# A change to a kernel

A Trainium2 kernel in Tile for eight cores. Each change is traced through the code before it is run; then its result is given, and at the end why.

## The inputs

From the reference program:

~~~python
kernel_name = 'mk_seq_preln_d2_jaxref_r4_a160ed'
~~~

The reference program's inputs, by name, type and shape, before any split over the cores:

~~~text
L0_attn_x: bfloat16 [2, 2048, 256]
L0_attn_Wqkv: bfloat16 [768, 256]
L0_attn_Wproj: bfloat16 [256, 256]
L0_attn_bproj: bfloat16 [256]
L0_ffn_gate_w: bfloat16 [8, 256]
L0_ffn_w1: bfloat16 [8, 256, 256]
L0_ffn_w3: bfloat16 [8, 256, 256]
L0_ffn_w2: bfloat16 [8, 256, 256]
L1_attn_Wq: bfloat16 [256, 256]
L1_attn_Wk: bfloat16 [256, 256]
L1_attn_Wv: bfloat16 [256, 256]
L1_attn_Wo: bfloat16 [256, 256]
L1_ffn_centroid: bfloat16 [8, 256]
L1_ffn_Wg: bfloat16 [8, 256, 684]
L1_ffn_bg: bfloat16 [8, 684]
L1_ffn_W1: bfloat16 [8, 256, 684]
L1_ffn_b1: bfloat16 [8, 684]
L1_ffn_W2: bfloat16 [8, 684, 256]
L1_ffn_b2: bfloat16 [8, 256]
~~~

## The kernel

This version passes the check below. Parts that the changes do not touch are left out, as marked.

~~~python
import math
import ml_dtypes
import numpy as np
from concourse import mybir
BF = mybir.dt.bfloat16
F32 = mybir.dt.float32
U32 = mybir.dt.uint32
AF = mybir.ActivationFunctionType
OP = mybir.AluOpType
AX = mybir.AxisListType
ALL = [list(range(8))]
CORES = ("core_a", "core_b", "hbm")
def input_shard_spec():
    return {
        "L0_attn_x": (None, CORES, None),
        "L0_ffn_w1": (CORES, None, None),
        "L0_ffn_w3": (CORES, None, None),
        "L0_ffn_w2": (CORES, None, None),
        "L1_attn_Wq": (CORES, None),
        "L1_attn_Wk": (CORES, None),
        "L1_attn_Wv": (CORES, None),
        "L1_attn_Wo": (CORES, None),
    }
def _consts():
    r = np.arange(128)
    ident = np.eye(128)
    same = (r[:, None] // 16) == (r[None, :] // 16)
# ... lines 28 to 34 left out
    iota = np.tile(np.arange(8.0)[None, :], (128, 1))
# ... lines 36 to 40 left out
def kernel(tc, ins, outs):
    nc = tc.nc
    V, S, G, T, Y = nc.vector, nc.scalar, nc.gpsimd, nc.tensor, nc.sync
# ... lines 44 to 48 left out
    with ExitStack() as es:
        cp = es.enter_context(tc.sbuf_pool(name="const", bufs=1))
        sp = es.enter_context(tc.sbuf_pool(name="small", bufs=3))
        wp = es.enter_context(tc.sbuf_pool(name="work0", bufs=1))
# ... lines 53 to 55 left out
        ET = mybir.EngineType
        es.enter_context(tc.manual_schedule(engines={ET.PE, ET.Activation, ET.DVE, ET.Pool}))
        rot = [0]
        def pm(shape, dt, name):
            rot[0] = (rot[0] + 1) % 3
            return px(shape, dt, name) if rot[0] == 2 else pg(shape, dt, name)
        def pg(shape, dt, name):
            return pp.tile(shape, dt, name=name, tag="gu", bufs=2)
        def px(shape, dt, name):
            return pp.tile(shape, dt, name=name, tag="x", bufs=1)
        def psc(shape, dt, name):
            return pp.tile(shape, dt, name=name, tag="sc", bufs=2)
        xin = l0.tile([128, 4, 256], BF, name="xin")
        Y.dma_start(out=xin[:], in_=ins["L0_attn_x"].rearrange("b (i p) d -> p (b i) d", p=128))
        cb = cp.tile([128, 264], BF, name="cb")
        S.dma_start(out=cb[:], in_=cb_d[:, :])
        rows = l0.tile([1, 256], BF, name="rows")
        S.dma_start(out=rows[:], in_=ins["L0_attn_bproj"][:].rearrange("(o d) -> o d", o=1))
        wl = l0.tile([128, 3, 2, 256], BF, name="wl")
        wqkv = l0.tile([128, 6, 256], BF, name="wqkv", tag="wqkv")
        cf = cp.tile([128, cf_np.shape[1]], F32, name="cf")
# ... lines 77 to 81 left out
        wa = l0.tile([128, 256], BF, name="wa")
        for m, nm in enumerate(("Wq", "Wk", "Wv", "Wo")):
            Y.dma_start(out=wa[32 * m:32 * m + 32, :], in_=ins["L1_attn_" + nm][:, :])
        wpr = l0.tile([128, 2, 256], BF, name="wpr")
        Y.dma_start(out=wpr[:], in_=ins["L0_attn_Wproj"].rearrange("(c p) d -> p c d", p=128))
        gc = cp.tile([16, 256], BF, name="gc")
        Y.dma_start(out=gc[0:8, :], in_=ins["L0_ffn_gate_w"][:, :])
        Y.dma_start(out=gc[8:16, :], in_=ins["L1_ffn_centroid"][:, :])
        brow = cp.tile([128, 128], BF, name="brow")
# ... lines 91 to 94 left out
        b2r = cp.tile([8, 256], BF, name="b2r")
# ... lines 96 to 106 left out
        onesb = cp.tile([1, 128], BF, name="onesb")
        V.memset(onesb[:], 1.0)
        vext = l0.tile([128, 4, 2, 129], BF, name="vext")
        V.memset(vext[:, :, :, 128:129], 1.0)
        vmes, kmes, kall, vall = [], [], [], []
        for b in range(2):
            vmes.append(cp.tile([128, 2, 16, 17], BF, name=f"vme{b}"))
            kmes.append([cp.tile([128, 256], BF, name=f"kme0{g}") for g in range(2)] if b == 0 else [cp.tile([128, 512], BF, name="kme1")])
            kall.append([cp.tile([128, 8, 256], BF, name=f"ka0{g}") for g in range(2)] if b == 0 else [cp.tile([128, 8, 512], BF, name="ka1")])
            vall.append(cp.tile([128, 8, 544], BF, name=f"va{b}"))
            V.memset(vmes[b][:, :, :, 16:17], 1.0)
        def keys(b, g):
            return kall[0][g][:] if b == 0 else kall[1][0][:].rearrange("p r (g t) -> p r g t", g=2)[:, :, g]
        wg = cp.tile([128, 2, 43 * 128], BF, name="wg")
        wu = cp.tile([128, 2, 43 * 128], BF, name="wu")
        def load_gu():
            for c in range(2):
                for w, nm in ((wg, "L1_ffn_Wg"), (wu, "L1_ffn_W1")):
                    for h in range(2):
                        Y.dma_start(out=w[:, c, h * 2736:(h + 1) * 2736].rearrange("p (e h) -> p e h", e=4),
                                    in_=ins[nm][4 * h:4 * h + 4, c * 128:(c + 1) * 128, :].rearrange("e p h -> p e h"))
        span = [(684 * e // 128, (684 * e + 683) // 128) for e in range(8)]
        need = [b // 4 for _, b in span]
        last_q = (43 - 1) // 4
        x1 = cp.tile([128, 4, 256], F32, name="x1")
        x2 = cp.tile([128, 4, 256], F32, name="x2")
        neglead, lead1 = cf[:, 181:182], cf[:, 182:183]
        EPS = 1e-6
        def ln(src, n, tag):
            st = sp.tile([128, n, 6], F32, name="st", tag="st" + tag)
            mv = sp.tile([128, n, 2], F32, name="mv", tag="mv" + tag)
            for t in range(n):
                V.bn_stats(st[:, t], src(t))
            for t in range(n):
                V.bn_aggr(mv[:, t], st[:, t])
            rs = sp.tile([128, n], F32, name="rs", tag="rs" + tag)
            ve = sp.tile([128, n], F32, name="ve", tag="ve" + tag)
            V.tensor_scalar(ve[:], mv[:, :, 1], 1e-5, None, op0=OP.add)
            G.tensor_tensor(rs[:], ve[:], eneg[:, :n], op=OP.pow)
            return mv, rs
        def pw(src, n, tag):
            o = sp.tile([128, n], F32, name="pw", tag="pw" + tag)
            G.tensor_tensor(o[:], src, epos[:, :n], op=OP.pow)
            return o
        def top2(lg, tag):
            m8 = sp.tile([128, 8], F32, name="m8", tag="m8" + tag)
            i8 = sp.tile([128, 8], U32, name="i8", tag="i8" + tag)
            f8 = sp.tile([128, 2], F32, name="f8", tag="f8" + tag)
            V.max(m8[:], lg)
            V.max_index(i8[:], m8[:], lg)
            V.tensor_copy(f8[:], i8[:, 0:2])
            return m8, f8
        def weights(dst, f8, th, half):
            w01 = sp.tile([128, 2], F32, name="w01", tag="w01")
            V.tensor_scalar(w01[:, 0:1], th[:], 0.5 * half, 0.5 * half, op0=OP.mult, op1=OP.add)
            V.tensor_scalar(w01[:, 1:2], th[:], -0.5 * half, 0.5 * half, op0=OP.mult, op1=OP.add)
            t1 = sp.tile([128, 8], F32, name="t1", tag="t1")
            t2 = sp.tile([128, 8], F32, name="t2", tag="t2")
            V.tensor_scalar(t1[:], iota8, f8[:, 0:1], w01[:, 0:1], op0=OP.is_equal, op1=OP.mult)
            V.tensor_scalar(t2[:], iota8, f8[:, 1:2], w01[:, 1:2], op0=OP.is_equal, op1=OP.mult)
            V.tensor_add(dst, t1[:], t2[:])
        def bcast(dst, src):
            with tc.collective(replica_groups=ALL, shared_outs=[dst[:]], sems=1) as cc:
                (r0,) = cc.sems
                n = cc.remote_dma_broadcast_einops(dst[:], src, remote_sem=r0, repeat="R p f -> S p R f")
                cc.wait_inc(r0, n, acquire=[dst[:]])
        wqkvT = l0.tile([128, 2, 768], BF, name="wqkvT")
        xnTs = [l0.tile([128, 2, 256], BF, name=f"xnT{b}") for b in range(2)]
        wmA = l0.tile([128, 1024], BF, name="wmA")
        wmB = l0.tile([128, 768], BF, name="wmB")
        wallA = cp.tile([128, 8, 1024], BF, name="wallA", tag="wallA")
        wallB = cp.tile([128, 8, 768], BF, name="wallB", tag="wallB")
# ... lines 179 to 186 left out
        xn = l0.tile([128, 4, 256], BF, name="xn")
# ... lines 188 to 206 left out
        phk = l0.tile([128, 4, 256], BF, name="phk")
        kvs = l0.tile([128, 4, 17], F32, name="kvs")
        kva = l0.tile([128, 8, 68], F32, name="kva")
# ... lines 210 to 217 left out
        qT = l0.tile([128, 2, 512], BF, name="qT")
        eq = l0.tile([128, 2, 512], BF, name="eq", tag="wqkv")
# ... lines 220 to 226 left out
        for b in range(2):
            kvp = kvps[b]
            ek = l0.tile([128, 2, 256], BF, name="ek", bufs=2)
# ... lines 230 to 234 left out
        for b in range(2):
# ... lines 236 to 240 left out
            km = l0.tile([128, 2, 8, 16], BF, name="km", bufs=2)
# ... lines 242 to 252 left out
        bbs = l0.tile([128, 256], BF, name="bbs")
# ... lines 254 to 266 left out
        wprT = l0.tile([128, 2, 256], BF, name="wprT")
# ... lines 268 to 272 left out
        gcT = cp.tile([128, 2, 16], BF, name="gcT")
# ... lines 274 to 277 left out
        kvr = l0.tile([128, 4, 17], F32, name="kvr")
        V.tensor_reduce(kvr[:].rearrange("p a b -> p (a b)"), kva[:].rearrange("p r f -> p f r"), axis=AX.X, op=OP.add)
        kvbd = l0.tile([128, 4, 8, 17], BF, name="kvbd")
# ... lines 281 to 283 left out
        def out0(b):
# ... lines 285 to 291 left out
            den = sp.tile([128, 2, 16], F32, name="den")
            V.tensor_scalar(den[:], o17[:, :, :, 16], 1e-6, None, op0=OP.add)
            V.reciprocal(den[:], den[:])
            oa = l0.tile([128, 2, 16, 16], BF, name="oa", bufs=2)
# ... lines 296 to 302 left out
            oT = l0.tile([128, 2, 2, 128], BF, name="oT", bufs=2)
# ... lines 304 to 306 left out
            for i in range(2):
                for c in range(2):
                    T.matmul(pj[:, i], oT[:, i, c], wprT[:, c], start=(c == 0), stop=(c == 1))
            V.tensor_add(x1[:, 2 * b:2 * b + 2], pj[:], x1[:, 2 * b:2 * b + 2])
            yield
        we0 = cp.tile([128, 4, 8], F32, name="we0")
        x2Ts = {}
        def moe0_head(b):
            mv, rs = ln(lambda t: x1[:, 2 * b + t], 2, "b")
            yield
            xms = []
            for i in range(2):
                xm = wp.tile([128, 256], BF, name="xm", bufs=2)
                xms.append(xm)
                V.tensor_scalar(xm[:], x1[:, 2 * b + i], mv[:, i, 0:1], rs[:, i:i + 1], op0=OP.subtract, op1=OP.mult)
            yield
            x2T = wp.tile([128, 2, 256], BF, name="x2T", bufs=2)
            x2Ts[b] = x2T
            tpm = pm([128, 2, 256], BF, "tpm")
            for i in range(2):
                for c in range(2):
                    T.transpose(tpm[:, c, i * 128:(i + 1) * 128], xms[i][:, c * 128:(c + 1) * 128], ident)
            S.copy(x2T[:], tpm[:])
            yield
        def moe0_route(b):
# ... lines 332 to 338 left out
            m8 = sp.tile([128, 2, 8], F32, name="rm8")
            i8 = sp.tile([128, 2, 8], U32, name="ri8")
            f8 = sp.tile([128, 2, 2], F32, name="rf8")
            dif = sp.tile([128, 2], F32, name="rdif")
# ... lines 343 to 349 left out
            th = sp.tile([128, 2], F32, name="rth")
            S.activation(th[:], dif[:], AF.Tanh, scale=0.5)
            yield
            w = sp.tile([128, 2, 2], F32, name="rw")
            V.tensor_scalar(w[:, 0], th[:], 0.5 * half, 0.5 * half, op0=OP.mult, op1=OP.add)
            V.tensor_scalar(w[:, 1], th[:], -0.5 * half, 0.5 * half, op0=OP.mult, op1=OP.add)
            tk = sp.tile([128, 2, 2, 8], F32, name="rtk")
# ... lines 357 to 361 left out
        def moe0_gu(b, e, defer=False):
# ... lines 363 to 368 left out
            sg = l0.tile([128, 2, 256], BF, name="sg", bufs=2)
            S.activation(sg[:], gu[:, 0], AF.Silu)
            def product():
                hh = wp.tile([128, 2, 256], BF, name="hh", bufs=3)
                V.tensor_mul(hh[:], sg[:], gu[:, 1])
                return hh
            return product if defer else product()
        def moe0_dn(b, e, hh, alloc):
            dp = alloc([128, 2, 256], F32, "dp")
            for i in range(2):
                for f in range(2):
                    T.matmul(dp[:, i], hh[:, f, i * 128:(i + 1) * 128], wallB[:, e, f * 256:(f + 1) * 256], start=(f == 0), stop=(f == 1))
            if alloc is not px and (b == 1 or e < 6):
                ys = l0.tile([128, 2, 256], BF, name="ys", bufs=2)
                for i in range(2):
                    S.mul(ys[:, i], dp[:, i], we0[:, 2 * b + i, e:e + 1])
                G.tensor_add(x1[:, 2 * b:2 * b + 2], x1[:, 2 * b:2 * b + 2], ys[:])
                return
            for i in range(2):
                t = 2 * b + i
                V.scalar_tensor_tensor(x1[:, t], dp[:, i], we0[:, t, e:e + 1], x1[:, t], op0=OP.mult, op1=OP.add)
        EARLY = 3
        def moe0_late(b):
            x2T = x2Ts[b]
            prev = None
            for e in range(EARLY, 8):
                gu = []
                for k in range(2):
                    gp = pg([128, 2, 256], F32, "g0")
                    for f in range(2):
                        for c in range(2):
                            T.matmul(gp[:, f], wallA[:, e, k * 512 + c * 256 + f * 128:k * 512 + c * 256 + f * 128 + 128], x2T[:, c], start=(c == 0), stop=(c == 1))
                    gu.append(gp)
                    if k == 0:
                        th = wp.tile([128, 2, 256], BF, name="th0", bufs=2)
                        S.activation(th[:], gp[:], AF.Tanh, scale=0.5)
                        yield
                ga = wp.tile([128, 2, 256], BF, name="ga0", bufs=2)
                V.scalar_tensor_tensor(ga[:], th[:], 1.0, gu[0][:], op0=OP.add, op1=OP.mult)
                hh = wp.tile([128, 2, 256], BF, name="hh", bufs=3)
                V.scalar_tensor_tensor(hh[:], ga[:], 0.5, gu[1][:], op0=OP.mult, op1=OP.mult)
                if prev is not None:
                    moe0_dn(b, e - 1, prev, px)
                prev = hh
                yield
            yield
            moe0_dn(b, 7, prev, px)
            yield
        waT = cp.tile([128, 2, 4, 256], BF, name="waT")
        qpad = cp.tile([128, 2, 2, 4, 256], BF, name="qpad")
        qss = []
        qwait = [False]
        def prep(b):
            st = sp.tile([128, 2, 6], F32, name="pst")
            mv = sp.tile([128, 2, 2], F32, name="pmv")
            for i in range(2):
                V.bn_stats(st[:, i], x1[:, 2 * b + i])
            for i in range(2):
                V.bn_aggr(mv[:, i], st[:, i])
            rs = sp.tile([128, 2], F32, name="prs")
            V.tensor_scalar(rs[:], mv[:, :, 1], 1e-5, None, op0=OP.add)
# ... lines 430 to 432 left out
            spt = wp.tile([128, 2, 256], F32, name="spt", bufs=1)
            ss = sp.tile([128, 2], F32, name="ss")
            sqj = wp.tile([128, 256], BF, name="sqj", bufs=1)
# ... lines 436 to 443 left out
            rt3 = sp.tile([128, 3, 2], F32, name="rt3")
# ... lines 445 to 452 left out
            z = sp.tile([128, 2], F32, name="z")
            w_ = sp.tile([128, 2], F32, name="w_")
            V.tensor_scalar(z[:], rt3[:, 0], 1.0 + EPS, None, op0=OP.max)
            V.tensor_add(w_[:], z[:], rt3[:, 1])
            lnw = sp.tile([128, 2], F32, name="lnw")
            d0 = sp.tile([128, 2], F32, name="d0")
            dn = sp.tile([128, 2], F32, name="dn")
# ... lines 460 to 466 left out
            fv = sp.tile([128, 2], F32, name="fv")
            V.scalar_tensor_tensor(fv[:], lnw[:], 0.001, dn[:], op0=OP.max, op1=OP.mult)
            vb = wp.tile([128, 2, 256], BF, name="vb")
# ... lines 470 to 473 left out
            vT = wp.tile([128, 2, 256], BF, name="vT")
# ... lines 475 to 480 left out
            def projmm(which):
                pr = pm([128, 2, 256], F32, "pr")
                for g in range(2):
                    for c in range(2):
                        T.matmul(pr[:, g], waT[:, c, which, g * 128:(g + 1) * 128], vT[:, c], start=(c == 0), stop=(c == 1))
                return pr
            def proj(which, pr=None):
                cl = wp.tile([128, 2, 256], BF, name="cl", bufs=2)
                pr = pr or projmm(which)
                V.tensor_scalar(cl[:], pr[:], lo5, hi5, op0=OP.max, op1=OP.min)
                sq = wp.tile([128, 2, 256], BF, name="sq", bufs=2)
                V.tensor_mul(sq[:], cl[:], cl[:])
                return cl, sq
            def vproj():
                vp = pm([128, 2, 256], F32, "vp")
                for i in range(2):
                    for c in range(2):
                        T.matmul(vp[:, i], vT[:, c, i * 128:(i + 1) * 128], waT[:, c, 2], start=(c == 0), stop=(c == 1))
                return vp
            def vfin(vp, cpy):
                cpy(vmes[b][:, :, :, 0:16], vp[:].rearrange("p i (h m) -> p i h m", h=16))
                bcast(vall[b], vmes[b][:].rearrange("p a b c -> p (a b c)"))
            qs = wp.tile([128, 2, 256], BF, name="qs", bufs=2)
            qss.append(qs)
            if b == 0:
                def mm(dst, which, g):
                    for c in range(2):
                        T.matmul(dst, waT[:, c, which, g * 128:(g + 1) * 128], vT[:, c], start=(c == 0), stop=(c == 1))
                def clip(pr, shape, tags):
                    cl = wp.tile(shape, BF, name="clh", tag=tags[0], bufs=2)
                    V.tensor_scalar(cl[:], pr[:], lo5, hi5, op0=OP.max, op1=OP.min)
                    sq = wp.tile(shape, BF, name="sqh", tag=tags[1], bufs=2)
                    return cl, sq
                def lead(sq, shape, alloc, tag):
                    sm = alloc(shape, F32, "sm")
                    T.matmul(sm[:], bsum, sq[:], start=True, stop=True)
                    x0 = wp.tile(shape, BF, name="x0h", tag=tag, bufs=2)
                    S.activation(x0[:], sm[:], AF.Sqrt, bias=xb1)
                    return x0
                def kfin(g, x0, cl):
                    V.scalar_tensor_tensor(kmes[0][g][:], x0, neglead, cl, op0=OP.mult, op1=OP.add)
                    bcast(kall[0][g], kmes[0][g][:])
                def qfin(g, x0, cl):
                    V.scalar_tensor_tensor(qs[:, g], x0, lead1, cl, op0=OP.mult, op1=OP.add)
                    for p_ in range(4):
                        V.tensor_scalar(qpad[:, 0, g, p_], qs[:, g], par[p_], None, op0=OP.mult)
# ... lines 527 to 546 left out
                qfin(1, xx[:, 1], c1[:, 1])
                return
            xe = wp.tile([128, 2, 2, 8, 16], BF, name="xe", bufs=1)
            V.memset(xe[:], 0.0)
            def roots(sq, sign):
                sm = px([128, 2, 2, 8], F32, "smt")
                for i in range(2):
                    for g in range(2):
                        T.matmul(sm[:, i, g], sq[:, g, i * 128:(i + 1) * 128], hsum, start=True, stop=True)
                yield
                sr = sp.tile([128, 32], F32, name="sr")
                V.tensor_scalar(sr[:], sm[:].rearrange("p a b c -> p (a b c)"), 1.0 + EPS, None, op0=OP.add)
                yield
                for k in range(4):
                    G.tensor_tensor(sr[:, 8 * k:8 * k + 8], sr[:, 8 * k:8 * k + 8], epos[:, 0:1].to_broadcast([128, 8]), op=OP.pow)
                    yield
                    if sign > 0:
                        yield
                yield
                V.tensor_scalar(xe[:, :, :, :, 0], sr[:].rearrange("p (a b c) -> p a b c", a=2, b=2), sign, None, op0=OP.mult)
                yield
                xt = px([128, 2, 256], BF, "xt")
                for i in range(2):
                    for g in range(2):
                        T.transpose(xt[:, g, i * 128:(i + 1) * 128], xe[:, i, g].rearrange("p h m -> p (h m)"), ident)
                roots_out.append(xt)
            roots_out = []
            clk, sqk = proj(1)
            yield
            vp = vproj()
            yield
            vfin(vp, V.tensor_copy)
            yield
            clq, sqq = proj(0)
            yield
            yield from roots(sqk, -1.0)
            V.tensor_add(kmes[1][0][:].rearrange("p (a b) -> p a b", a=2), roots_out[0][:], clk[:])
            bcast(kall[1][0], kmes[1][0][:])
            qwait[0] = True
            yield
            qwait[0] = False
            yield from roots(sqq, 1.0)
            V.tensor_add(qs[:], roots_out[1][:], clq[:])
            yield
            for p_ in range(4):
                V.tensor_scalar(qpad[:, b, :, p_], qs[:], par[p_], None, op0=OP.mult)
            yield
        def drain(it):
            for _ in it:
                pass
        def chain(*its):
            for it in its:
                yield from it
        bcol = cp.tile([128, 2, 43], BF, name="bcol")
        bcolf = cp.tile([128, 2, 43], F32, name="bcolf")
        csqb = cp.tile([128, 8], F32, name="csqb")
        def late_consts():
            tpb = pm([128, 128], BF, "tpb")
            T.transpose(tpb[:], brow[:], ident)
            yield
            V.tensor_scalar(bcol[:, 0], tpb[:, 0:43], 0.5, None, op0=OP.mult)
            V.tensor_copy(bcol[:, 1], tpb[:, 64:64 + 43])
            for k in range(2):
                V.tensor_copy(bcolf[:, k], tpb[:, 64 * k:64 * k + 43])
            csq = sp.tile([16, 1], F32, name="csq")
            cj = wp.tile([16, 256], BF, name="cj")
            V.scalar_tensor_tensor(cj[:], gc[:], 1.0, gc[:], op0=OP.mult, op1=OP.mult, accum_out=csq[:])
            cdg = sp.tile([16, 16], F32, name="cdg")
            V.tensor_scalar(cdg[:], id16, csq[:], None, op0=OP.mult)
            yield
            cq_p = pm([128, 16], F32, "cq_p")
            T.matmul(cq_p[:], onesf[0:16, :], cdg[:], start=True, stop=True)
            yield
            V.tensor_copy(csqb[:], cq_p[:, 8:16])
            yield
        def idle(n):
            for _ in range(n):
                yield
        def wat_copies():
            wat = wallB[:, :, 512:768].rearrange("p r (c m e) -> p c m r e", c=2, m=4)
            for c in range(2):
                for m in range(4):
                    G.tensor_copy(waT[:, c, m].rearrange("p (r e) -> p r e", r=8), wat[:, c, m])
                yield
        o0, o1, h0 = out0(0), out0(1), moe0_head(0)
        h1 = moe0_head(1)
        for it in (o0, o1, o0, o0, o1, o0, o1, h0, o1, h0, h0, h1):
            next(it)
        drain(wat_copies())
# ... lines 636 to 647 left out
        for k, _ in enumerate(p0):
# ... lines 649 to 661 left out
        def load_wd():
            for h, es_ in enumerate(((0, 1, 3, 4), (2, 5, 6, 7))):
                n = sum(span[e][1] - span[e][0] + 1 for e in es_)
                wd = cp.tile([128, n, 256], BF, name=f"wd{h}", tag=("wallB", "wallA")[h])
                base, edges = 0, set()
                for e in es_:
                    j0, j1 = span[e]
                    wds[e] = (wd, base)
                    if 684 * e > 128 * j0:
                        edges.add(base)
                    edges.add(base + j1 - j0)
                    base += j1 - j0 + 1
                for k in sorted(edges):
                    V.memset(wd[:, k], 0.0)
                yield
                for e in es_:
                    j0, j1 = span[e]
                    k, w = wds[e][1], ins["L1_ffn_W2"][e]
                    r0 = 0
                    if 684 * e > 128 * j0:
                        r0 = 128 * (j0 + 1) - 684 * e
                        Y.dma_start(out=wd[128 - r0:128, k], in_=w[0:r0])
                        k += 1
                    m = (684 - r0) // 128
                    Y.dma_start(out=wd[:, k:k + m], in_=w[r0:r0 + 128 * m].rearrange("(c p) d -> p c d", p=128))
                    if r0 + 128 * m < 684:
                        Y.dma_start(out=wd[0:684 - r0 - 128 * m, k + m], in_=w[r0 + 128 * m:684])
            yield
        def gate_gu():
            V.memset(wg[:, :, 5472:5504], 0.0)
            V.memset(wu[:, :, 5472:5504], 0.0)
            for w in (wg, wu):
                for c in range(2):
                    for h in range(2):
                        V.tensor_copy(w[0:1, c, h * 2736:h * 2736 + 1], vall[0][0:1, 0, 0:1])
            load_gu()
        cond = []
        def flag():
            mx = sp.tile([128, 5], F32, name="mx")
            for k, kt in enumerate(kmes[0] + kmes[1]):
                V.tensor_reduce(mx[:, k:k + 1], kt[:], axis=AX.X, op=OP.min)
                yield from idle(3)
            for b in range(2):
                V.tensor_reduce(mx[:, 3 + b:4 + b], qss[b][:].rearrange("p a b -> p (a b)"), axis=AX.X, op=OP.max)
                yield from idle(3)
            m2 = sp.tile([128, 2], F32, name="m2")
            V.tensor_reduce(m2[:, 0:1], mx[:, 0:3], axis=AX.X, op=OP.min)
            V.tensor_reduce(m2[:, 1:2], mx[:, 3:5], axis=AX.X, op=OP.max)
            fl = cp.tile([128, 8, 2], F32, name="fl")
            bcast(fl, m2[:])
            for _ in range(5):
                yield
            fm = sp.tile([128, 2], BF, name="fm")
            V.tensor_reduce(fm[:, 0:1], fl[:, :, 0], axis=AX.X, op=OP.min)
            V.tensor_reduce(fm[:, 1:2], fl[:, :, 1], axis=AX.X, op=OP.max)
            yield
            ft = px([1, 2, 128], BF, "ft")
            for k in range(2):
                T.transpose(ft[:, k], fm[:, k:k + 1], ident)
            f2_ = sp.tile([1, 2], F32, name="f2_")
            V.tensor_reduce(f2_[:, 0:1], ft[:, 0], axis=AX.X, op=OP.min)
            V.tensor_reduce(f2_[:, 1:2], ft[:, 1], axis=AX.X, op=OP.max)
            V.tensor_scalar(f2_[:, 0:1], f2_[:, 0:1], -1.0, f2_[:, 1:2], op0=OP.mult, op1=OP.mult)
            V.tensor_scalar(f2_[:, 0:1], f2_[:, 0:1], 80.0, None, op0=OP.is_gt)
            bad = cp.tile([1, 1], mybir.dt.int32, name="bad")
            V.tensor_copy(bad[:], f2_[:, 0:1])
            yield
            yield
            cond.append(nc.values_load(bad[0:1, 0:1], min_val=0, max_val=1))
            yield
        steps = [(blk, g, r, c) for blk in range(4) for g in range(2) for r in range(8) for c in range(2)]
        scs, pts, avs, osb = {}, {}, {}, {}
        def emit_scores(s):
            blk, g, r, c = steps[s]
            b, i = blk // 2, blk % 2
            kk = keys(b, g)
            sc = psc([128, 2, 4, 128], F32, "scr")
            for j in range(2):
                T.matmul(sc[:, j], kk[64 * j:64 * j + 64, r, c * 128:(c + 1) * 128],
                         qpad[64 * j:64 * j + 64, b, g, :, i * 128:(i + 1) * 128], start=True, stop=True)
            scs[s] = sc
        def emit_exp(s):
            pt = wq.tile([128, 2, 4, 128], BF, name="pt", bufs=3 + 2)
            S.activation(pt[:].rearrange("p a b c -> p (a b c)"), scs.pop(s)[:].rearrange("p a b c -> p (a b c)"), AF.Exp, scale=0.25)
            pts[s] = pt
        def emit_av(s):
            blk, g, r, c = steps[s]
            first = s % 32 == 0
            last = s % 32 == 31
            if first:
                avs[blk] = pp.tile([128, 16, 17], F32, name="av", tag="av", bufs=1)
            av = avs[blk]
            vv = vall[blk // 2][:].rearrange("p r (c h m) -> p r c h m", c=2, h=16)
            pt = pts.pop(s)
            for j in range(2):
                for p_ in range(4):
                    h = 8 * g + 4 * j + p_
                    T.matmul(av[:, h], pt[:, j, p_], vv[:, r, c, h], start=first, stop=(r == 7 and c == 1), skip_group_check=True)
                    first = False
            if last:
                rec = sp.tile([128, 16], F32, name="rec")
                V.reciprocal(rec[:], av[:, :, 16])
                o_sb = wq.tile([128, 16, 16], BF, name="o_sb")
                V.tensor_mul(o_sb[:], av[:, :, 0:16], rec[:].unsqueeze(2).to_broadcast([128, 16, 16]))
                osb[blk] = o_sb
        info = {}
        def pro(t, gap=1, last=False):
# ... lines 769 to 773 left out
            oT = wq.tile([128, 2, 128], BF, name="oT2", bufs=1)
# ... lines 775 to 779 left out
            o2s = wq.tile([128, 256], F32, name="o2s", bufs=1)
            V.tensor_copy(o2s[:], o2[:])
            junk = wq.tile([128, 256], F32, name="junk", bufs=1)
            n2 = sp.tile([128, 1], F32, name="n2")
# ... lines 784 to 786 left out
            ex = sp.tile([128, 1], F32, name="ex")
# ... lines 788 to 790 left out
            ri = sp.tile([128, 2], F32, name="ri")
# ... lines 792 to 795 left out
            sh = sp.tile([128, 1], F32, name="sh")
# ... lines 797 to 799 left out
            s2 = sp.tile([128, 1], F32, name="s2")
# ... lines 801 to 810 left out
            xm = wq.tile([128, 256], BF, name="xm2", bufs=1)
# ... lines 812 to 816 left out
            x3T = wq.tile([128, 2, 128], BF, name="x3T")
            V.tensor_copy(x3T[:], tp[:])
            x3h = x3T
            if not last:
                x3h = wq.tile([128, 2, 128], BF, name="x3h")
                V.tensor_scalar(x3h[:], tp[:], 0.5, None, op0=OP.mult)
            xf = wq.tile([128, 256], F32, name="xf2", bufs=1)
            V.tensor_scalar(xf[:], x2[:, t], mv[:, 0, 0:1], rs[:, 0:1], op0=OP.subtract, op1=OP.mult)
            xsq = sp.tile([128, 1], F32, name="xsq")
            V.scalar_tensor_tensor(junk[:], xf[:], 1.0, xf[:], op0=OP.mult, op1=OP.mult, accum_out=xsq[:])
            we = sp.tile([128, 8], F32, name="we1")
# ... lines 828 to 832 left out
            d2 = sp.tile([128, 8], F32, name="d2")
# ... lines 834 to 839 left out
            dif = sp.tile([128, 1], F32, name="dif2")
            V.tensor_sub(dif[:], ds[:, 0:1], ds[:, 1:2])
            yield
            th = sp.tile([128, 1], F32, name="th")
# ... lines 844 to 846 left out
            web = sp.tile([128, 8], BF, name="web")
            V.tensor_copy(web[:], we[:])
            yield
            wtp = px([8, 128], BF, "wtp")
            T.transpose(wtp[:], web[:], ident)
            weT = sp.tile([8, 128], BF, name="weT")
            V.tensor_copy(weT[:], wtp[:])
            yield
            bp = px([128, 256], F32, "bp")
            T.matmul(bp[:], weT[:], b2r[:], start=True, stop=True)
            V.tensor_add(x2[:, t], bp[:], x2[:, t])
            yield
        def chunks(q):
            return range(4 * q, min(4 * q + 4, 43))
        def gmm(dst, w, q, xT):
            for k, j in enumerate(chunks(q)):
                for c in range(2):
                    T.matmul(dst[:, k], w[:, c, 128 * j:128 * j + 128], xT[:, c], start=(c == 0), stop=(c == 1))
        def pav(shape, dt, name):
            return pp.tile(shape, dt, name=name, tag="av", bufs=1)
        def down_mm(e, st, alloc):
            dp = alloc([128, 256], F32, "dp1")
            wd, base = wds[e]
            j0, j1 = span[e]
            for j in range(j0, j1 + 1):
                T.matmul(dp[:], st[j // 4][:, j % 4], wd[:, base + j - j0], start=(j == j0), stop=(j == j1))
            return dp
        def down_add(t, e, dp):
            we = info[t][2]
            if e == 7:
                yms[t] = wq.tile([128, 256], BF, name="ym")
            V.scalar_tensor_tensor(yms[t][:] if e == 7 else x2[:, t], dp[:], we[:, e:e + 1], x2[:, t], op0=OP.mult, op1=OP.add)
        yms = {}
        def store(t):
            ym = yms[t]
            ya = wq.tile([128, 8, 256], BF, name="ya", bufs=1)
            bcast(ya, ym[:])
            ob = out[t // 2].rearrange("(r i p) d -> i p r d", r=8, i=2)
            Y.dma_start(out=ob[t % 2], in_=ya[:])
        f2 = "p a b -> p (a b)"
        use_act = [False]
        def moe1(t):
            x3h, x3T, we, _ = info[t]
            raw, st = {}, {}
            def gate(q, mul):
                gb, th, ub = raw.pop(q)
                n = len(chunks(q))
                ga = wq.tile([128, 4, 128], BF, name="ga1")
                V.scalar_tensor_tensor(ga[:, :n].rearrange(f2), th[:, :n].rearrange(f2), 1.0, gb[:, :n].rearrange(f2), op0=OP.add, op1=OP.mult)
                hh = wq.tile([128, 4, 128], BF, name="hh1", bufs=5)
                mul(hh[:, :n], ga[:, :n], ub[:, :n])
                st[q] = hh
            for h in range(2 * last_q + 6):
                q = h // 2
                if q <= last_q:
                    n, j = len(chunks(q)), 4 * q
                if h % 2 == 0:
                    if use_act[0] and q <= last_q:
                        gate(q - 1, V.tensor_mul)
                        yield from moe1_tail(t, q, st)
                        return
                    if q <= last_q:
                        gp = pg([128, 4, 128], F32, "gp1")
                        gmm(gp, wg, q, x3h)
                        gb = wq.tile([128, 4, 128], BF, name="gb1")
                        V.tensor_add(gb[:, :n], gp[:, :n], bcol[:, 0, j:j + n].unsqueeze(2).to_broadcast([128, n, 128]))
                    if 1 <= q <= last_q + 1:
                        gate(q - 1, G.tensor_mul)
                elif q <= last_q:
                    up = pg([128, 4, 128], F32, "up1")
                    gmm(up, wu, q, x3T)
                    ub = wq.tile([128, 4, 128], BF, name="ub1")
                    V.tensor_add(ub[:, :n], up[:, :n], bcol[:, 1, j:j + n].unsqueeze(2).to_broadcast([128, n, 128]))
                    th = wq.tile([128, 4, 128], BF, name="th1")
                    S.activation(th[:, :n], gb[:, :n], AF.Tanh)
                    raw[q] = (gb, th, ub)
                for e in range(8):
                    if 2 * need[e] + 5 == h:
                        down_add(t, e, down_mm(e, st, px))
                yield
            store(t)
            yield
        rot3 = [0]
        full = [False]
        held, adds = [], []
        def flush(keep=0):
            while adds:
                down_add(*adds.pop())
            while len(held) > keep:
                st, p_, u_, sgs = held.pop(0)
                if not isinstance(sgs, list):
                    n = len(chunks(p_))
                    hh = wq.tile([128, 4, 128], BF, name="hh1", bufs=5)
                    V.tensor_mul(hh[:, :n], sgs[:, :n], u_[:, :n])
                    st[p_] = hh
                    continue
                hh = wq.tile([128, 4, 128], BF, name="hh2", bufs=6)
                for k, j in enumerate(chunks(p_)):
                    V.scalar_tensor_tensor(hh[:, k], u_[:, k], bcolf[:, 1, j:j + 1], sgs[k][:], op0=OP.add, op1=OP.mult)
                st[p_] = hh
        def moe1_tail(t, q0=0, st=None):
            x3h, x3T, we, gs = info[t]
            st = {} if st is None else st
            rest_of = q0 > 0
            todo = [e for e in range(8) if 2 * need[e] + 5 >= 2 * q0]
            for q in range(q0, last_q + (4 if rest_of else 3)):
                nxt = None
                if q <= last_q:
                    rot3[0] += 1
                    if rot3[0] % 3 == 0:
                        g_, u_ = pg([128, 4, 128], F32, "gt1")[:], pg([128, 4, 128], F32, "ut1")[:]
                    else:
                        gu = psc([128, 2, 4, 128], F32, "gu1")
                        g_, u_ = gu[:, 0], gu[:, 1]
                    gmm(g_, wg, q, x3h)
                    gmm(u_, wu, q, x3T)
                    if rest_of and not full[0]:
                        flush(1)
                        sg = wq.tile([128, 4, 128], BF, name="sg4", tag="th1")
                        ub = wq.tile([128, 4, 128], BF, name="ub4", tag="ub1")
                        for k, j in enumerate(chunks(q)):
                            S.activation(sg[:, k], g_[:, k], AF.Silu, bias=bcolf[:, 0, j:j + 1], scale=gs)
                        for k, j in enumerate(chunks(q)):
                            S.activation(ub[:, k], u_[:, k], AF.Identity, bias=bcolf[:, 1, j:j + 1])
                        nxt = (st, q, ub, sg)
                    sgs = []
                    for k, j in enumerate(chunks(q) if nxt is None else ()):
                        sg = wq.tile([128, 128], BF, name="sg1", tag=("th1", "gb1", "ub1", "ga1")[k])
                        S.activation(sg[:], g_[:, k], AF.Silu, bias=bcolf[:, 0, j:j + 1], scale=gs)
                        sgs.append(sg)
                    nxt = nxt or (st, q, u_, sgs)
                flush(0 if nxt is None or not rest_of else 1)
                if nxt:
                    held.append(nxt)
                while not full[0] == 1 and todo and need[todo[0]] + (3 if rest_of else 2) <= q:
                    while adds:
                        down_add(*adds.pop())
                    e = todo.pop(0)
                    adds.append((t, e, down_mm(e, st, pav)))
                yield
            flush()
            store(t)
            yield
        N = len(steps)
        sideA = chain(moe0_late(1), prep(1), flag())
        sideB = chain(load_wd(), late_consts())
        pros, moes = [], []
        emit_scores(0)
        for s in range(N):
# ... lines 996 to 1000 left out
            if s >= 2 and not (qwait[0] and s < 48):
                next(sideA, None)
            if s >= 20:
                next(sideB, None)
            if s >= 32 and s % 32 == 3 + 1:
                t = s // 32 - 1
                pros.append((t, pro(t)))
            for t, p in pros:
                next(p, None)
                if t in info and len(moes) <= t:
                    moes.append(moe1(t))
            if s % (8 if s < 64 else 4):
                for m in moes:
                    if next(m, 0) != 0:
                        break
            if s >= 3:
                emit_av(s - 3)
        for s in range(N - 3, N):
            emit_av(s)
        use_act[0] = True
        rest = chain(*moes)
        p = pro(3, 0, True)
        next(rest, None)
        next(p)
        npro = 1
        while 3 not in info:
            next(p)
            npro += 1
            if npro <= 5:
                full[0] = npro == 5
                next(rest, None)
        full[0] = 2
        next(p)
        pace = [2, 2, 1, 1]
        for q, _ in enumerate(moe1_tail(3)):
# ... lines 1036 to 1042 left out
        def exact(t):
            b, i = t // 2, t % 2
            mx = wq.tile([128, 16, 4], F32, name="mxs")
            mq = wq.tile([128, 16], BF, name="mq")
# ... lines 1047 to 1055 left out
            nm = wq.tile([16, 16, 128], BF, name="nm")
            V.tensor_mul(nm[:], tp[:].unsqueeze(1).to_broadcast([16, 16, 128]), id16.unsqueeze(2).to_broadcast([16, 16, 128]))
            mb = wq.tile([128, 16, 128], BF, name="mb")
# ... lines 1059 to 1070 left out
        with tc.If(cond[0] != 0):
            with tc.sbuf_pool(name="work2", bufs=1) as wq:
                on16 = wq.tile([16, 128], BF, name="on16")
# ... lines 1074 to 1078 left out
~~~

## The check

Each version is built for the chip and then run in the instruction-level simulator with its race detector on. The run must end, and the outputs must be finite and agree with the reference within bounds. A version can fail by a data race, a semaphore race, a deadlock, NaN or inf, wrong values, a read of memory that it has not written, or a refusal by the build. The simulator fills memory that was never written with NaN and refuses most reads of bytes that still belong to an earlier tile. Tile gives a tile its slot at its first write; tiles of one tag take their slots in the order in which the code first writes them, while other ready work may be reordered; a deadlock over slots is found when the kernel is built.

## Change 1, to the kernel above

~~~diff
--- before.py
+++ after.py
@@ -390,6 +390,15 @@
         EARLY = 3
         def moe0_late(b):
             x2T = x2Ts[b]
+            def dn(e, hh):
+                dp = px([128, 2, 256], F32, "dp")
+                for i in range(2):
+                    for f in range(2):
+                        T.matmul(dp[:, i], hh[:, f, i * 128:(i + 1) * 128], wallB[:, e, f * 256:(f + 1) * 256], start=(f == 0), stop=(f == 1))
+                    yield 262
+                for i in range(2):
+                    t = 2 * b + i
+                    V.scalar_tensor_tensor(x1[:, t], dp[:, i], we0[:, t, e:e + 1], x1[:, t], op0=OP.mult, op1=OP.add)
             prev = None
             for e in range(EARLY, 8):
                 gu = []
@@ -398,21 +407,24 @@
                     for f in range(2):
                         for c in range(2):
                             T.matmul(gp[:, f], wallA[:, e, k * 512 + c * 256 + f * 128:k * 512 + c * 256 + f * 128 + 128], x2T[:, c], start=(c == 0), stop=(c == 1))
+                        if f == 0:
+                            yield 262
                     gu.append(gp)
                     if k == 0:
                         th = wp.tile([128, 2, 256], BF, name="th0", bufs=2)
                         S.activation(th[:], gp[:], AF.Tanh, scale=0.5)
-                        yield
-                ga = wp.tile([128, 2, 256], BF, name="ga0", bufs=2)
-                V.scalar_tensor_tensor(ga[:], th[:], 1.0, gu[0][:], op0=OP.add, op1=OP.mult)
-                hh = wp.tile([128, 2, 256], BF, name="hh", bufs=3)
-                V.scalar_tensor_tensor(hh[:], ga[:], 0.5, gu[1][:], op0=OP.mult, op1=OP.mult)
+                    else:
+                        ga = wp.tile([128, 2, 256], BF, name="ga0", bufs=2)
+                        V.scalar_tensor_tensor(ga[:], th[:], 1.0, gu[0][:], op0=OP.add, op1=OP.mult)
+                        hh = wp.tile([128, 2, 256], BF, name="hh", bufs=3)
+                        V.scalar_tensor_tensor(hh[:], ga[:], 0.5, gu[1][:], op0=OP.mult, op1=OP.mult)
+                    yield 262
                 if prev is not None:
-                    moe0_dn(b, e - 1, prev, px)
+                    yield from dn(e - 1, prev)
                 prev = hh
-                yield
-            yield
-            moe0_dn(b, 7, prev, px)
+            yield
+            yield
+            yield from dn(7, prev)
             yield
         waT = cp.tile([128, 2, 4, 256], BF, name="waT")
         qpad = cp.tile([128, 2, 2, 4, 256], BF, name="qpad")
@@ -858,19 +870,25 @@
             yield
         def chunks(q):
             return range(4 * q, min(4 * q + 4, 43))
-        def gmm(dst, w, q, xT):
+        def gmm(dst, w, q, xT, ks=(0, 1, 2, 3)):
             for k, j in enumerate(chunks(q)):
+                if k not in ks:
+                    continue
                 for c in range(2):
                     T.matmul(dst[:, k], w[:, c, 128 * j:128 * j + 128], xT[:, c], start=(c == 0), stop=(c == 1))
         def pav(shape, dt, name):
             return pp.tile(shape, dt, name=name, tag="av", bufs=1)
         def down_mm(e, st, alloc):
+            return [dp for _, dp in down_part(e, st, alloc)][-1]
+        def down_part(e, st, alloc):
             dp = alloc([128, 256], F32, "dp1")
             wd, base = wds[e]
             j0, j1 = span[e]
             for j in range(j0, j1 + 1):
                 T.matmul(dp[:], st[j // 4][:, j % 4], wd[:, base + j - j0], start=(j == j0), stop=(j == j1))
-            return dp
+                if j == j0 + 2:
+                    yield 393, dp
+            yield 131 * (j1 - j0 - 2), dp
         def down_add(t, e, dp):
             we = info[t][2]
             if e == 7:
@@ -907,26 +925,36 @@
                         return
                     if q <= last_q:
                         gp = pg([128, 4, 128], F32, "gp1")
-                        gmm(gp, wg, q, x3h)
+                        gmm(gp, wg, q, x3h, (0, 1))
+                        yield 264
+                        gmm(gp, wg, q, x3h, (2, 3))
                         gb = wq.tile([128, 4, 128], BF, name="gb1")
                         V.tensor_add(gb[:, :n], gp[:, :n], bcol[:, 0, j:j + n].unsqueeze(2).to_broadcast([128, n, 128]))
                     if 1 <= q <= last_q + 1:
                         gate(q - 1, G.tensor_mul)
+                    if q <= last_q:
+                        yield 132 * (n - 2)
                 elif q <= last_q:
                     up = pg([128, 4, 128], F32, "up1")
-                    gmm(up, wu, q, x3T)
+                    gmm(up, wu, q, x3T, (0, 1))
+                    yield 264
+                    gmm(up, wu, q, x3T, (2, 3))
                     ub = wq.tile([128, 4, 128], BF, name="ub1")
                     V.tensor_add(ub[:, :n], up[:, :n], bcol[:, 1, j:j + n].unsqueeze(2).to_broadcast([128, n, 128]))
                     th = wq.tile([128, 4, 128], BF, name="th1")
                     S.activation(th[:, :n], gb[:, :n], AF.Tanh)
                     raw[q] = (gb, th, ub)
+                    yield 132 * (n - 2)
                 for e in range(8):
                     if 2 * need[e] + 5 == h:
-                        down_add(t, e, down_mm(e, st, px))
-                yield
+                        for c, dp in down_part(e, st, px):
+                            yield c
+                        down_add(t, e, dp)
+            yield
             store(t)
             yield
         rot3 = [0]
+        entered = [False]
         full = [False]
         held, adds = [], []
         def flush(keep=0):
@@ -946,6 +974,7 @@
                 st[p_] = hh
         def moe1_tail(t, q0=0, st=None):
             x3h, x3T, we, gs = info[t]
+            entered[0] = True
             st = {} if st is None else st
             rest_of = q0 > 0
             todo = [e for e in range(8) if 2 * need[e] + 5 >= 2 * q0]
@@ -991,6 +1020,20 @@
         sideA = chain(moe0_late(1), prep(1), flag())
         sideB = chain(load_wd(), late_consts())
         pros, moes = [], []
+        def advance(it, credit):
+            while credit > 0:
+                c = next(it, None)
+                if c is None:
+                    break
+                credit -= c
+            return credit
+        def all_moes():
+            for t in range(3):
+                while t not in info:
+                    yield
+                yield from moe1(t)
+        rest = all_moes()
+        ca = cm = 0
         emit_scores(0)
         for s in range(N):
             if s + 1 < N:
@@ -999,7 +1042,7 @@
             if s == 4:
                 gate_gu()
             if s >= 2 and not (qwait[0] and s < 48):
-                next(sideA, None)
+                ca = advance(sideA, min(ca, 0) + 450)
             if s >= 20:
                 next(sideB, None)
             if s >= 32 and s % 32 == 3 + 1:
@@ -1007,18 +1050,14 @@
                 pros.append((t, pro(t)))
             for t, p in pros:
                 next(p, None)
-                if t in info and len(moes) <= t:
-                    moes.append(moe1(t))
-            if s % (8 if s < 64 else 4):
-                for m in moes:
-                    if next(m, 0) != 0:
-                        break
+            cm = advance(rest, min(cm, 0) + 540)
             if s >= 3:
                 emit_av(s - 3)
         for s in range(N - 3, N):
             emit_av(s)
         use_act[0] = True
-        rest = chain(*moes)
+        while not entered[0]:
+            next(rest)
         p = pro(3, 0, True)
         next(rest, None)
         next(p)
~~~

### Trace

1. The hunks, in order.
   - `moe0_late`: a local generator `dn` replaces `moe0_dn(..., px)`, and `yield 262` stands after each half of a gate or up tile and after each half of a down tile. It touches PSUM tags "gu" (2 slots) and "x" (1 slot), `wallA`, `wallB`, `th0`, `ga0`, `hh`, `x1`.
   - `gmm` gains `ks`. `down_mm` is built on a new generator `down_part`, which yields inside and after the matmuls into `dp1`.
   - `moe1`: the tiles `gp1` and `up1` are filled in two parts with yields. The down product is taken through `down_part(e, st, px)`, yielding before `down_add`. The closing `yield` moves out of the `h` loop.
   - `entered` is a flag set in `moe1_tail`.
   - `advance`, `all_moes`, and the credits `ca` (450 per step) and `cm` (540 per step) replace at most one `next` per step.
   - After the loop, `rest` is the same generator, run until `entered[0]`.

2. `advance`: a plain `yield` gives None and breaks, so it costs one turn. A number lowers the credit. `min(ca, 0) + 450` carries a debt only. A finished iterator also gives None, so no StopIteration escapes. This closes.

3. `moe0_late(1)` by hand. Expert 3 yields 4 times and experts 4 to 7 yield 6 times, 28 yields of 262 in all, or 7336. From s=2 the credit after 16 steps is 7200, which covers all 28 yields by s=17 with `ca` = -136. At s=18 and s=19 the two plain yields pass. At s=20 the credit 450 takes `dn(7, prev)`: the i=0 matmuls (188 left), then the i=1 matmuls (-74).

4. Does `load_wd` overwrite `wallB` too early? It starts at `if s >= 20: next(sideB, None)`, and its first memset takes tag "wallB". At s=20 sideA is advanced before sideB, so all four matmuls of `dn(7)` that read `wallB` are emitted first. The last `wallA` read lies earlier, and `wd1` is written at s=21. The DVE memset waits for PE work that needs `hh`, written earlier. The margin is exact, but it closes.

5. `dn` holds an "x" slot across `yield 262`. Up to s=21 no other printed "x" user runs: `info` is empty, `pro` starts at s=36, `late_consts` starts at s=23 after three turns of `load_wd`, and scores and values use tags "sc" and "av". The last read of `dp` is emitted at s=21. In "gu", both tiles of an expert are read by the `ga` and `hh` lines before the next expert's tile opens. This closes.

6. `prep(1)` now starts at s=22 instead of s=14. The scores of step 64 are emitted at s=63 and read `qpad` for b=1. From the resumption after `qwait`, 13 further turns reach the `qpad` writes, so resumption at s=48 gives s=61, in time. Whether the left-out lines of `prep` hold so many yields that resumption slips past 49 is not printed. No finding is drawn from it.

7. `down_part` in `moe1`. The spans are e0: 0..5, e1: 5..10, e2: 10..16, e3: 16..21. An expert therefore costs 393 plus 393 or 524, against at most 540 of credit in one step. One product cannot complete within a fresh step: 540-393 = 147, next 147-393 = -246, and the generator stops before `down_add(t, e, dp)`. With less credit it stops after the first three matmuls, with the rest of the accumulation unissued. So each product is normally left open over a step boundary, holding the only slot of `px` (`tag="x", bufs=1`).

8. Who else opens "x" in between? In the next step, `for t, p in pros: next(p, None)` comes before `cm = advance(rest, ...)`. `pro` opens `wtp = px([8, 128], ...)` and `bp = px([128, 256], ...)`. `flag`, in sideA, opens `ft` and `roots` opens `xt`. All of those are advanced before `rest`.

9. What follows from such a meeting? Case one: three matmuls of `dp1` are emitted, then `T.transpose(wtp[:], ...)`, then the remaining `dp1` matmuls. PE is in `manual_schedule`, so the order stands. The transpose waits for the release of `dp1`, which needs matmuls behind it on the same queue. Case two: all `dp1` matmuls are emitted but `down_add` is not. The transpose waits for a DVE read, while the DVE queue first holds `V.tensor_copy(weT[:], wtp[:])`, which needs that transpose. Either way there is a cycle over one slot. The old code ran `down_add(t, e, down_mm(e, st, px))` in one turn, so the slot was never open between turns.

10. Do the windows overlap? A `moe1` costs about 11352 for gate and up plus about 50 × 131 = 6550 for the downs, some 17900, or about 33 steps. `pro` starts at s=36, 68 and 100. `moe1(0)` can start only when `info[0]` exists, some turns after s=36, so with about 33 steps it runs past s=68 and into `pro(1)`. `moe1(1)` then covers the start of `pro(2)` at s=100. A `dp1` is open for about 37 percent of the spent credit, and each `pro` opens the slot several times (`wtp`, `bp`, and possibly others in partly left-out lines). `flag` adds `ft`. Escape needs every one of these to fall in a gap. The exact turn numbers depend on left-out yields, so a particular collision is not fixed, but some collision is very likely.

11. Could the tile slot be granted otherwise? Tiles of one tag are first written in code order, and "x" has one slot, so no second buffer saves it. The Trainium skill's PSUM page bounds the space at 8 banks, and the tags gu 2, x 1, sc 2 and av 1 are fixed by the code.

12. Remaining places. For the last q, n=3: `gmm` with (2, 3) does only k=2, and the cost 132 is positive. `dp` after the `for c, dp` loop is the finished tile. `[dp for _, dp in ...][-1]` in `down_mm` returns the same tile with all its matmuls. In the tail, `while not entered[0]: next(rest)` ends once a `moe1` reaches an even h with q <= last_q. The accumulation split across turns keeps `start`/`stop` on the same group in its own bank, so the values are unaffected.

13. Weighing. The `wallB` handover closes within one step, and `prep(1)` lateness is only possible. The open `dp1` in the single "x" slot, with `pro` or `flag` opening the same tag before it is closed, gives a cycle that is found when the kernel is built, ahead of any numeric fault. The forecast is a deadlock over that slot. The remaining doubt is the unprinted turn counts.

Verdict before the run: it deadlocks (chance of passing: 17 in 100).

### Result

The version deadlocked.

~~~text
concourse.bass_interp.DeadlockException: Deadlock detected!
Tile o2_1590 (needed by I-1591, InstMatmult from kernel.py::791) is waiting for a slot of tag 'x' of pool 'ps' (bufs=1); all of that tag's slots are held by smt_1585.
If the tiles on a line above must be live at the same time, raise bufs= for their tag or give some of them another tag.
Core 0, ins I-1592, InstMatmult from kernel.py::791 deadlocked waiting for instruction I-1591, InstMatmult from kernel.py::791 to start in instruction I-1592
Core 0, ins I-1594, InstTensorCopy from kernel.py::793 deadlocked waiting for instruction I-1592, InstMatmult from kernel.py::791 to complete in instruction I-1594
Core 0, ins I-1597, InstTensorScalarPtr from kernel.py::796 deadlocked waiting for instruction I-1594, InstTensorCopy from kernel.py::793 to complete in instruction I-1597
Core 0, ins I-1598, InstTensorScalarPtr from kernel.py::797 deadlocked waiting for instruction I-1597, InstTensorScalarPtr from kernel.py::796 to complete in instruction I-1598
Core 0, ins I-1600, InstTensorTensor from kernel.py::149 deadlocked waiting for instruction I-1598, InstTensorScalarPtr from kernel.py::797 to complete in instruction I-1600
Core 0, ins I-1602, InstTensorTensor from kernel.py::800 deadlocked waiting for instruction I-1600, InstTensorTensor from kernel.py::149 to complete in instruction I-1602
Core 0, ins I-1603, InstMatmult from kernel.py::771 deadlocked waiting for instruction I-1592, InstMatmult from kernel.py::791 to start in instruction I-1603
Core 0, ins I-1604, InstMatmult from kernel.py::771 deadlocked waiting for instruction I-1603, InstMatmult from kernel.py::771 to start in instruction I-1604
Core 0, ins I-1605, InstMatmult from kernel.py::771 deadlocked waiting for instruction I-1603, InstMatmult from kernel.py::771 to start in instruction I-1605
Core 0, ins I-1605, InstMatmult from kernel.py::771 deadlock
~~~

## Trying a fix

The message names `o2_1590` of `pro` waiting for tag 'x' (bufs=1), held by `smt_1585` of `roots`; its end is cut. `roots` yields between the matmuls into `sm` and `V.tensor_scalar(sr[:], sm[:]...)`. In that gap `pro` puts the `o2` matmuls I-1591 and I-1592 on the PE queue and the copy I-1594 on DVE, ahead of the read that would free `sm`: a cycle. The change moved the start of `prep(1)` from step 14 to 22, likely laying the first `roots` over `pro(0)`. One repair is to write and read `sm` in one turn; this leaves the new pacing alone. `moe1` has the same slip: `yield c` leaves `dp1` open, so here all its parts and `down_add` are put before the yield. `dn` closes its `dp` by step 21, before any `pro`.

~~~diff
--- before.py
+++ after.py
@@ -566,5 +566,4 @@
                     for g in range(2):
                         T.matmul(sm[:, i, g], sq[:, g, i * 128:(i + 1) * 128], hsum, start=True, stop=True)
-                yield
                 sr = sp.tile([128, 32], F32, name="sr")
                 V.tensor_scalar(sr[:], sm[:].rearrange("p a b c -> p (a b c)"), 1.0 + EPS, None, op0=OP.add)
@@ -948,7 +947,7 @@
                 for e in range(8):
                     if 2 * need[e] + 5 == h:
-                        for c, dp in down_part(e, st, px):
-                            yield c
-                        down_add(t, e, dp)
+                        parts = list(down_part(e, st, px))
+                        down_add(t, e, parts[-1][1])
+                        yield sum(c for c, _ in parts)
             yield
             store(t)
~~~

`sm` and `dp1` are now opened, filled and read within one turn, so the printed code of `pro` and `flag` can no longer land between. Each `roots` is one turn shorter, which brings the `qpad` writes forward and helps step 64. A down product costs up to 917 at once, and `cm` carries the debt. Left-out lines of `pro` may hold an "x" tile over a yield, and the place where `moe1(2)` enters the tail rests on unprinted turns. A pass is more likely than not. Chance of passing: 69 in 100.

The patched version passed the check.

The run confirms that no slot cycle remains with both edits; the patched version was not run on a chip. The `sm` edit cures the fault; the `moe1` edit closes an open tile that no run tested alone. Writing and reading `sm` in one turn is one repair, not the only one: another tag for it, or turn counts that keep `pro` out of the gap, would also break this cycle. Given up are the split of down products in `moe1` and one idle turn per `roots`. `vp`, `tpb` and `cq_p` still stay open across a yield, and `pm` can put them on "x". That the first `roots` met `pro(0)` stays a guess at left-out lines.

## Why change 1 failed

The rule is that tag "x" has one slot and `manual_schedule` keeps PE and DVE in code order, so no access that the open tile still needs may stand behind an instruction that waits for the tag's next tile. Issuing the last reader before anything else opens the tag is the plain way to keep this. It comes from the code and the message. `roots` already yielded with its tile open before the change. Only turn counts protected it: `moe0_late` took 12 turns, and that earlier start likely kept the open tile clear of `pro(0)`.

On a chip. The build stops while the instructions are being ordered, so no program exists and nothing reaches a chip.

The trace in hindsight. The outcome came by a wrong pair: step 13 blames "The open `dp1`", whereas the message's holder is `smt`. Steps 8 and 9 had the right mechanism and the right waiting generator, `pro`, but named its tiles `wtp` and `bp`, not `o2`. Step 9 is false in "the slot was never open between turns": `roots` already left `smt` open across a yield. Step 8 lists only `xt` for `roots` and so misses the holder. Step 6 saw `prep(1)` move from s=14 to s=22 but tested it only against `qpad`. Step 10 rested on left-out yields, as it says. The `dp1` collision was never reached; the patched version rules it out by running `down_add` before the yield. Recounted and right: 7336, 13 turns to s=61, 50 chunks, 17900.

To carry over. When a change alters how many turns an interleaved generator takes, check every tile that stays open across a yield, including in untouched generators behind it, against the others that open the same tag and may find all its slots held. A tag with one slot leaves the least room.
